# A change to a kernel

A Trainium2 kernel in raw Bass. Each change is traced through the code before it is run; then its result is given, and at the end why.

## The inputs

From the reference program:

~~~python
kernel_name = 'mk_decoder_postln_d4_seqx_r4_43de13'
~~~

The reference program's inputs, by name, type and shape:

~~~text
x: float32 [2, 1024, 256]
ctx_1024: float32 [2, 154, 256]
mask_1xSxS2_ff0: float32 [1, 1024, 154]
L0_attn_Wq: float32 [256, 256]
L0_attn_Wk: float32 [256, 256]
L0_attn_Wv: float32 [256, 256]
L0_attn_Wb: float32 [256, 4]
L0_attn_conv_q: float32 [256, 1, 4]
L0_attn_conv_k: float32 [256, 1, 4]
L0_attn_conv_v: float32 [256, 1, 4]
L0_attn_g: float32 [64]
L0_attn_Wo: float32 [256, 256]
L0_xattn_Wq: float32 [256, 256]
L0_xattn_bq: float32 [256]
L0_xattn_Wk: float32 [256, 16]
L0_xattn_bk: float32 [16]
L0_xattn_Wv: float32 [256, 16]
L0_xattn_bv: float32 [16]
L0_xattn_Wo: float32 [256, 256]
L0_xattn_bo: float32 [256]
L0_ffn_index_b: int32 [512]
L0_ffn_index_t: int32 [512]
L0_ffn_sw1: float32 [128, 256]
L0_ffn_sb1: float32 [128]
L0_ffn_sw2: float32 [128, 256]
L0_ffn_sb2: float32 [128]
L0_ffn_sw3: float32 [256, 128]
L0_ffn_sb3: float32 [256]
L0_ffn_s_ln_g: float32 [128]
L0_ffn_s_ln_b: float32 [128]
L0_ffn_sg_w: float32 [1, 256]
L0_ffn_sg_b: float32 [1]
L0_ffn_eg_w: float32 [8, 256]
L0_ffn_eg_b: float32 [8]
L0_ffn_exp_bias: float32 [8]
L0_ffn_ew1: float32 [8, 128, 256]
L0_ffn_eb1: float32 [8, 128]
L0_ffn_ew2: float32 [8, 128, 256]
L0_ffn_eb2: float32 [8, 128]
L0_ffn_ew3: float32 [8, 256, 128]
L0_ffn_eb3: float32 [8, 256]
L0_ffn_sel_ln_g: float32 [128]
L0_ffn_sel_ln_b: float32 [128]
L1_attn_W_dq: float32 [256, 64]
L1_attn_W_uq: float32 [64, 256]
L1_attn_q_ln_g: float32 [64]
L1_attn_q_ln_b: float32 [64]
L1_attn_W_dkv: float32 [256, 64]
L1_attn_W_ukv: float32 [64, 512]
L1_attn_kv_ln_g: float32 [64]
L1_attn_kv_ln_b: float32 [64]
L1_attn_W_o: float32 [256, 256]
L1_xattn_kernel_q: float32 [1, 1, 256, 256]
L1_xattn_kernel_k: float32 [1, 1, 256, 256]
L1_xattn_kernel_v: float32 [1, 1, 256, 256]
L1_xattn_bias_q: float32 [256]
L1_xattn_bias_k: float32 [256]
L1_xattn_bias_v: float32 [256]
L1_ffn_w_gate: float32 [1024, 256]
L1_ffn_w_up: float32 [1024, 256]
L1_ffn_w_down: float32 [256, 1024]
L2_attn_W_qkv: float32 [768, 256]
L2_attn_W_out: float32 [256, 256]
L2_xattn_Wq: float32 [256, 256]
L2_xattn_bq: float32 [256]
L2_xattn_Wk: float32 [256, 256]
L2_xattn_bk: float32 [256]
L2_xattn_Wv: float32 [256, 256]
L2_xattn_bv: float32 [256]
L2_xattn_Wo: float32 [256, 256]
L2_xattn_bo: float32 [256]
L2_ffn_wqkv: float32 [2, 256, 1536]
L2_ffn_q_scale: float32 [2, 64]
L2_ffn_k_scale: float32 [2, 64]
L2_ffn_wo: float32 [2, 512, 256]
L2_ffn_ln_g: float32 [2, 256]
L2_ffn_ln_b: float32 [2, 256]
L2_ffn_w1: float32 [2, 256, 1364]
L2_ffn_b1: float32 [2, 1364]
L2_ffn_w2: float32 [2, 682, 256]
L2_ffn_b2: float32 [2, 256]
L3_attn_W_in: float32 [256, 1024]
L3_attn_conv_w: float32 [512, 1, 4]
L3_attn_conv_b: float32 [512]
L3_attn_W_out: float32 [512, 256]
L3_xattn_Wq: float32 [256, 256]
L3_xattn_bq: float32 [256]
L3_xattn_Wkv: float32 [256, 512]
L3_xattn_bkv: float32 [512]
L3_xattn_Wo: float32 [256, 256]
L3_xattn_bo: float32 [256]
L3_ffn_Wg: float32 [8, 256]
L3_ffn_W1: float32 [8, 256, 1024]
L3_ffn_b1: float32 [8, 1024]
L3_ffn_W2: float32 [8, 1024, 256]
L3_ffn_b2: float32 [8, 256]
~~~

## The kernel

This version passes the check below. Parts that the changes do not touch are left out, as marked.

~~~python
from contextlib import ExitStack, contextmanager
import numpy as np
import concourse.bass as bass
from concourse import mybir
F32 = mybir.dt.float32
BF16 = mybir.dt.bfloat16
I32 = mybir.dt.int32
U32 = mybir.dt.uint32
ALU = mybir.AluOpType
ACT = mybir.ActivationFunctionType
AX = mybir.AxisListType.X
P = 128
B = 2
S = 1024
# ... lines 15 to 21 left out
CTX = 154
LN_EPS = 1e-5
NEG = -1e30
# ... lines 25 to 51 left out
def setup(nc, K, w):
    K.late_count += 16 * 2
    with phase(nc, K.sems, "loaded ones_set masks_set") as (block, s):
# ... lines 55 to 65 left out
        def _(pool):
# ... lines 67 to 86 left out
            select(K.above[:], ALU.is_ge, 0, [[-1, P]], 1, fill=NEG).then_inc(s["masks_set"], 1)
            select(K.below[:], ALU.is_ge, 0, [[1, P]], -1, fill=NEG).then_inc(s["masks_set"], 1)
            select(K.live_keys[:], ALU.is_ge, CTX - P - 1, [[0, 1]], -1, src=K.ones[:, 0:1]).then_inc(s["masks_set"], 1)
def finish(nc, K, wt, src, n_k, bias=None, relu=False, weights_at=None, w=None):
# ... lines 91 to 93 left out
    with ExitStack() as es, phase(nc, K.sems, names) as (block, s):
        st = sbuf(es, nc, "ln_stats", [P, NT, 9])
        warm = sbuf(es, nc, "warm", [P, 1])
        pair = lambda p: range(2 * p, 2 * p + 2)
# ... lines 98 to 140 left out
        def _(dve):
# ... lines 142 to 172 left out
            for t in pair(LAST):
                tok = K.Xtok[:, t, :]
                dve.tensor_scalar(tok, tok, st[:, t, 0:1], st[:, t, 8:9], ALU.subtract, ALU.mult).then_inc(s["last_tok_done"], 1)
            for t in pair(LAST):
# ... lines 177 to 183 left out
        def _(act):
            def normalise(p):
                act.wait_ge(s["recip_done"], p + 1)
                for t in pair(p):
                    tok = K.Xtok[:, t, :]
                    act.activation(tok, tok, ACT.Identity, bias=st[:, t, 2:3], scale=st[:, t, 8:9]).then_inc(s["tok_done"], 1)
            def copy(p):
                for t in pair(p):
# ... lines 192 to 205 left out
    K.cur = 1 - K.cur
def finish_features(nc, K, wt, src, n_k, bias, res):
    xo = K.XT[1 - K.cur]
    with ExitStack() as es, phase(nc, K.sems, "y_done sum_done turned stats_done std_done tok_done back_turned copied") as (block, s):
        rT = sbuf(es, nc, "rT", [P, 2, DC, BLK])
        st = sbuf(es, nc, "ln_stats", [P, NT, 9])
        pair = lambda p: range(2 * p, 2 * p + 2)
# ... lines 213 to 218 left out
        def _(pe):
# ... lines 220 to 225 left out
            def turn(p):
                if p >= 2:
                    pe.wait_ge(s["tok_done"], 2 * (p - 1))
                for t in pair(p):
# ... lines 230 to 233 left out
            def turn_back(p):
                for t in pair(p):
# ... lines 236 to 253 left out
        def _(dve):
# ... lines 255 to 258 left out
            def stats(p):
                dve.wait_ge(s["turned"], p + 1)
                for t in pair(p):
                    dve.bn_stats(st[:, t, 2:8], summed(t))
                dve.drain()
                for t in pair(p):
                    last = dve.bn_aggr(st[:, t, 0:2], st[:, t, 2:8])
                last.then_inc(s["stats_done"], 1)
            def normalise(p):
# ... lines 268 to 271 left out
                for t in pair(p):
# ... lines 273 to 285 left out
        def _(act):
            for p in range(NT // 2 + 1):
# ... lines 288 to 290 left out
                for t in pair(p - 1) if p > 0 else ():
# ... lines 292 to 295 left out
    K.cur = 1 - K.cur
def project(nc, K, es, n_m, n_k, wt, src, evac_act, evac_dve, n_blk=NB, loads=(), late=(), width=lambda j: BLK, weights_at=None):
    K.late_count += 16 * len(late)
    with phase(nc, K.sems, "loaded done act_out dve_out") as (block, s):
# ... lines 300 to 309 left out
        def _(pe):
# ... lines 311 to 313 left out
            for n, (m, j) in enumerate(steps):
# ... lines 315 to 320 left out
        def _(act):
# ... lines 322 to 324 left out
            for n, (m, j) in enumerate(steps):
# ... lines 326 to 329 left out
        def _(dve):
# ... lines 331 to 333 left out
            for n, (m, j) in enumerate(steps):
# ... lines 335 to 357 left out
def copy_to(dst, bias=None, relu=False):
# ... lines 359 to 361 left out
        return act.activation(dst(m, j), src, ACT.Relu if relu else ACT.Identity, bias=bias(m))
# ... lines 363 to 392 left out
def local_loads(K, w, l):
    pre = f"L2f{l}_"
    return ((early_L2_ffn(K), w[pre + "Wqkv"]), (K.tab[:], w["L2f_tab"]), (K.sc[:].rearrange("p i d -> p (i d)"), spread(w[pre + "s"])))
def early_loads(K, w, sublayer):
# ... lines 397 to 400 left out
        src = [w[pre + n] for n in ("Wq", "Wk", "Wv", "Wo", "bq", "bk", "bv")] + [spread(w[pre + "bo"])]
        return tuple(zip(early_cross(K), src))
    if sublayer is L0_ffn:
        own = slice(L0E * P, (L0E + 1) * P)
        return tuple(zip(early_L0_ffn(K), (w["L0f_W1"][:, :, own], w["L0f_W2"][:, :, own], w["L0f_b1"], w["L0f_b2"])))
# ... lines 406 to 411 left out
        src = [w["L2x_" + n] for n in ("Wq", "Wk", "Wv", "Wo", "bq", "bk")] + [spread(w["L2x_bv"]), spread(w["L2x_bo"])]
# ... lines 413 to 428 left out
def ctx_values(nc, K, V, Wv, bias_row, relu, live=True):
    with phase(nc, K.sems, "done summed") as (block, s):
        @block.tensor
        def _(pe):
            for n in range(2 * B):
                b, kt = divmod(n, 2)
# ... lines 435 to 438 left out
        def _(dve):
            for n in range(2 * B):
                b, kt = divmod(n, 2)
# ... lines 442 to 456 left out
def L1_xattn(nc, K, w):
    hold_ffn_weights(nc, K)
    with ExitStack() as es:
# ... lines 460 to 473 left out
        with phase(nc, K.sems, "done relued masked") as (block, s):
# ... lines 475 to 478 left out
            def _(pe):
                for n in range(2 * NB):
                    j, kt = divmod(n, 2)
# ... lines 482 to 486 left out
            def _(act):
                for n in range(2 * NB):
                    act.wait_ge(s["done"], n + 1)
                    j, kt = divmod(n, 2)
                    act.activation(ST[:, kt, j * BLK:(j + 1) * BLK], K.bank[n][:], ACT.Relu, scale=float(D) ** -0.5).then_inc(s["relued"], 1)
            @block.vector
            def _(dve):
                for n in range(2 * NB):
                    dve.wait_ge(s["relued"], n + 1)
                    j, kt = divmod(n, 2)
                    st = ST[:, kt, j * BLK:(j + 1) * BLK]
                    dve.tensor_tensor(st, st, maskT[:, kt, (j % 2) * BLK:(j % 2 + 1) * BLK], ALU.add)
        finish(nc, K, lambda k, t: V[:, t // (S // P), k, :], tile_of_block(ST), 2, relu=True)
HEADS = 16
HD = D // HEADS
HPC = P // HD
HK = HPC * CTX
PAIRS_C = HPC // 2
# ... lines 505 to 511 stand in the diff
def inner(ap, n):
    return ap.unsqueeze(2).broadcast_to((ap.shape[0], ap.shape[1], n))
def cross_attention(nc, K, w, pre, scale, alibi=False):
    with ExitStack() as es:
        Wq, Wk, Wv, Wo, bq, bk, bv, bo = early_cross(K)
        OT = K.XT[K.cur]
        with ExitStack() as inside:
            Vb = sbuf(inside, nc, "Vblocks", [P, DC, B, PKT, PAIRS_C, 2 * HD])
            Kb = sbuf(inside, nc, "Kblocks", [P, DC, B, HK])
            QT = sbuf(inside, nc, "QT", [P, DC, TOK])
            Pr = sbuf(inside, nc, "probs", [P, 2 * 2 * HK])
            sign = sbuf(inside, nc, "sign", [P, HPC])
            late = ()
            if alibi:
                rel = sbuf(inside, nc, "rel", [P, S // P, CTX])
                slopes = sbuf(inside, nc, "slopes", [P, HEADS])
                late = ((rel[:], w[pre + "rel"]), (slopes[:], spread(w[pre + "slopes"])))
            with ExitStack() as temp:
# ... lines 530 to 537 left out
                with phase(nc, K.sems, "spread turned out") as (block, s):
                    VbT = Pr[:].rearrange("p (n hk) -> p n hk", hk=HK)
                    @block.vector
                    def _(dve):
                        dve.tensor_scalar(sign[:], K.head_rows[:], -scale, None, ALU.mult)
                        for n in range(DC * B):
                            c, b = divmod(n, B)
                            dve.tensor_tensor(VbT[:, n, :].rearrange("p (h k) -> p h k", h=HPC), middle(VT[:, c, b * 256:b * 256 + CTX], HPC),
                                              inner(K.head_rows[:], CTX), ALU.mult).then_inc(s["spread"], 1)
                        dve.drain()
                        for n in range(DC * B):
                            c, b = divmod(n, B)
                            dve.tensor_tensor(Kb[:, c, b, :].rearrange("p (h k) -> p h k", h=HPC), middle(KT[:, c, b * 256:b * 256 + CTX], HPC),
                                              inner(sign[:], CTX), ALU.mult)
                    @block.tensor
                    def _(pe):
                        for n in range(DC * B):
                            pe.wait_ge(s["spread"], n + 1)
                            for i, r in enumerate(PAIR_ROWS):
                                if PKT * n + i >= 8:
                                    pe.wait_ge(s["out"], PKT * n + i - 7)
                                for g in range(PAIRS_C):
                                    last = pe.transpose(K.bank[(PKT * n + i) % 8][0:r, g * P:(g + 1) * P],
                                                        VbT[:, n, g * PK + i * P:g * PK + i * P + r], K.ident[:])
                                last.then_inc(s["turned"], 1)
                    @block.scalar
                    def _(act):
                        for n in range(DC * B):
                            c, b = divmod(n, B)
                            for i, r in enumerate(PAIR_ROWS):
                                act.wait_ge(s["turned"], PKT * n + i + 1)
                                for g in range(PAIRS_C):
                                    own = g * P + g * 2 * HD
                                    last = act.activation(Vb[0:r, c, b, i, g, :], K.bank[(PKT * n + i) % 8][0:r, own:own + 2 * HD], ACT.Copy)
                                last.then_inc(s["out"], 1)
            PT = sbuf(inside, nc, "probsT", [P, 2, PAIRS_C * PKT, P])
            stat = sbuf(inside, nc, "stat", [P, 2, 3, HPC])
            Rx = sbuf(inside, nc, "recip_spread", [P, 2, P])
            RT = sbuf(inside, nc, "recipT", [P, 2, P])
            if alibi:
                bias_of = sbuf(inside, nc, "alibi", [P, 2, HPC, CTX])
                arrive(nc, K)
            names = "biased recip_spread recip_turned scored min_done exp_done recip_done turned probs_out probs_out_act recip_out pv_done out"
            with phase(nc, K.sems, names) as (block, s):
# ... lines 582 to 584 left out
                sc = lambda n, g: K.bank[3 * (n % 2) + g]
# ... lines 586 to 588 left out
                def _(pool):
                    def bias(m):
                        if m >= 2:
                            pool.wait_ge(s["min_done"], 3 * B * (m - 1))
                        tt, c, _ = order[B * m]
                        pool.tensor_tensor(bias_of[:, m % 2], middle(rel[:, tt, :], HPC), inner(slopes[:, c * HPC:(c + 1) * HPC], CTX), ALU.mult).then_inc(s["biased"], 1)
                    if alibi:
                        bias(0)
                    for n in range(steps):
                        if alibi and n % B == 0 and n // B + 1 < steps // B:
                            bias(n // B + 1)
                        pool.wait_ge(s["recip_done"], n + 1)
                        if n >= 2:
                            pool.wait_ge(s["recip_turned"], n - 1)
                        pool.tensor_copy(Rx[:, n % 2, :].rearrange("p (h d) -> p h d", h=HPC), inner(st(n, 2), HD)).then_inc(s["recip_spread"], 1)
                @block.tensor
                def _(pe):
# ... lines 606 to 620 stand in the diff
                            pair, i = divmod(j, PKT)
                            r = PAIR_ROWS[i]
                            last = pe.transpose(sc(n, g)[0:r, (j % 4) * P:(j % 4 + 1) * P], probs(n)[:, pair * PK + i * P:pair * PK + i * P + r], K.ident[:])
                        last.then_inc(s["turned"], 1)
                    def values(n):
                        _, c, b = order[n]
                        if n >= 2:
                            pe.wait_ge(s["out"], n - 1)
                        pe.wait_ge(s["probs_out"], 2 * n + 2)
                        pe.wait_ge(s["probs_out_act"], n + 1)
                        for i, r in enumerate(PAIR_ROWS):
                            for g in range(PAIRS_C):
                                own = slice(2 * HD * g, 2 * HD * (g + 1))
                                last = pe.matmul(K.bank[6 + n % 2][own, 0:P], Vb[0:r, c, b, i, g, :], PT[0:r, n % 2, PKT * g + i, :],
                                                 start=(i == 0), stop=(i == PKT - 1), skip_group_check=True)
                        last.then_inc(s["pv_done"], 1)
                        pe.wait_ge(s["recip_spread"], n + 1)
                        pe.transpose(K.bank[6 + n % 2][:, P:2 * P], Rx[:, n % 2, :], K.ident[:]).then_inc(s["recip_turned"], 1)
                    scores(0)
                    for n in range(steps):
                        if n + 1 < steps:
                            scores(n + 1)
                        for g in range(3):
                            turn(n, g)
                        if n >= 1:
                            values(n - 1)
                    values(steps - 1)
                @block.vector
# ... lines 649 to 655 stand in the diff
                            if g == 0:
                                dve.wait_ge(s["biased"], n // B + 1)
                            for i, h in enumerate(heads):
                                ins = dve.tensor_tensor_reduce(probs(n)[:, h * CTX:(h + 1) * CTX], sc(n, g)[:, i * CTX:(i + 1) * CTX],
                                                               bias_of[:, (n // B) % 2, h, :], 1.0, -NEG, ALU.add, ALU.min, st(n, 0)[:, h:h + 1])
# ... lines 661 to 668 stand in the diff
                        dve.tensor_copy(PT[:, n % 2, 4 * g:4 * g + 4, :], sc(n, g)[:].rearrange("p (i k) -> p i k", i=4)).then_inc(s["probs_out"], 1)
                    def output(n):
# ... lines 671 to 681 stand in the diff
                        probs_out(n, 0)
                        probs_out(n, 2)
                        dve.wait_ge(s["exp_done"], 3 * n + 3)
                        if n >= 2:
                            dve.wait_ge(s["recip_spread"], n - 1)
                        dve.reciprocal(st(n, 2), st(n, 1)).then_inc(s["recip_done"], 1)
                        if n >= 2:
                            output(n - 2)
                    output(steps - 2)
                    output(steps - 1)
                @block.scalar
                def _(act):
                    def recip_out(n):
                        act.wait_ge(s["recip_turned"], n + 1)
                        if n >= 2:
                            act.wait_ge(s["out"], n - 1)
                        act.activation(RT[:, n % 2, :], K.bank[6 + n % 2][:, P:2 * P], ACT.Copy).then_inc(s["recip_out"], 1)
                    def probs_out(n):
                        act.wait_ge(s["turned"], 3 * n + 2)
                        if n >= 2:
                            act.wait_ge(s["pv_done"], n - 1)
                        act.activation(PT[:, n % 2, 4:8, :], sc(n, 1)[:].rearrange("p (i k) -> p i k", i=4), ACT.Copy).then_inc(s["probs_out_act"], 1)
                    for n in range(steps):
                        if n >= 2:
# ... lines 706 to 718 stand in the diff
                            if h == 3 and n >= 2:
                                recip_out(n - 2)
                    probs_out(steps - 1)
                    recip_out(steps - 2)
                    recip_out(steps - 1)
        if alibi:
            hold_experts(nc, K)
        finish(nc, K, lambda k, t: Wo[:, k, :], tile_of_block(OT), DC, bias=bo[:], w=w)
        K.experts_ahead = ()
def L0_xattn_layout(i):
    return {"L0x_Wq": rows(i["L0_xattn_Wq"]), "L0x_Wk": rows(np.tile(i["L0_xattn_Wk"], (1, HEADS))),
            "L0x_Wv": rows(np.tile(i["L0_xattn_Wv"], (1, HEADS))), "L0x_Wo": rows(i["L0_xattn_Wo"]),
            "L0x_bq": cols(i["L0_xattn_bq"]), "L0x_bk": cols(np.tile(i["L0_xattn_bk"], HEADS)),
            "L0x_bv": cols(np.tile(i["L0_xattn_bv"], HEADS)), "L0x_bo": np.asarray(i["L0_xattn_bo"])}
def L0_xattn(nc, K, w):
    cross_attention(nc, K, w, "L0x_", float(HD) ** -0.5)
def L3_xattn_layout(i):
    Wkv, bkv = np.asarray(i["L3_xattn_Wkv"]), np.asarray(i["L3_xattn_bkv"])
    rel = np.abs(np.arange(CTX)[None, :] - np.arange(S)[:, None] - (CTX - S)).astype(np.float32)
# ... lines 738 to 740 left out
def L3_xattn(nc, K, w):
    cross_attention(nc, K, w, "L3x_", float(HD) ** -0.5, True)
# ... lines 743 to 746 left out
def L2_xattn(nc, K, w):
    with ExitStack() as es:
# ... lines 749 to 758 left out
        scale = float(D) ** -0.5
        Pr = sbuf(es, nc, "probs", [P, 3, CTX])
        PT = sbuf(es, nc, "probsT", [P, 2, 2, BLK])
        low, total, recip = (sbuf(es, nc, n, [P, 4]) for n in ("low", "total", "recip"))
        score_bank = lambda t: K.bank[(0, 1, 6, 7)[t % 4]]
        with phase(nc, K.sems, "zeroed scored max_done exp_done recip_done normed turned probs_out pv_done out") as (block, s):
            @block.gpsimd
            def _(pool):
                pool.memset(PT[:, :, 1, :], 0.0).then_inc(s["zeroed"], 1)
            @block.tensor
            def _(pe):
                def score(t):
                    if t >= 4:
                        pe.wait_ge(s["exp_done"], t - 3)
                    for k in range(DC):
                        last = pe.matmul(score_bank(t)[:, 0:CTX], QT[:, k, t * P:(t + 1) * P], KT[:, k, (t // 8) * 256:(t // 8) * 256 + CTX],
                                         start=(k == 0), stop=(k == DC - 1))
                    last.then_inc(s["scored"], 1)
                def values(j, h):
                    pe.wait_ge(s["probs_out"], TPB * (j + 1))
                    if j >= 1:
                        pe.wait_ge(s["out"], DC * (j - 1) + h + 1)
                    for kt in range(2):
                        last = pe.matmul(K.bank[4 + h][:], V[:, j // 2, kt, h * P:(h + 1) * P], PT[:, j % 2, kt, :], start=(kt == 0), stop=(kt == 1))
# ... lines 783 to 785 left out
                for t in range(NT):
# ... lines 787 to 789 left out
                    if t >= 2:
                        pe.wait_ge(s["probs_out"], t - 1)
                    pe.transpose(K.bank[2 + t % 2][:, 0:P], Pr[:, t % 3, 0:P], K.ident[:])
                    pe.transpose(K.bank[2 + t % 2][0:CTX - P, P:2 * P], Pr[:, t % 3, P:CTX], K.ident[:]).then_inc(s["turned"], 1)
# ... lines 794 to 798 left out
            def _(dve):
                def maximum(t):
                    dve.wait_ge(s["scored"], t + 1)
                    if t >= 4:
                        dve.wait_ge(s["exp_done"], t - 3)
                    dve.reduce_max(low[:, t % 4:t % 4 + 1], score_bank(t)[:, 0:CTX], AX)
                    dve.drain()
                    dve.tensor_scalar(low[:, t % 4:t % 4 + 1], low[:, t % 4:t % 4 + 1], -scale, None, ALU.mult).then_inc(s["max_done"], 1)
# ... lines 807 to 823 left out
            def _(act):
                def exp(t):
# ... lines 826 to 830 left out
                    act.activation(Pr[:, t % 3, :], score_bank(t)[:, 0:CTX], ACT.Exp, bias=low[:, t % 4:t % 4 + 1], scale=scale,
                                   accum_out=total[:, t % 4:t % 4 + 1]).then_inc(s["exp_done"], 1)
# ... lines 833 to 835 left out
                for t in range(NT):
# ... lines 837 to 840 left out
                    cols_ = slice((t % TPB) * P, (t % TPB + 1) * P)
                    act.activation(PT[:, j % 2, 0, cols_], K.bank[2 + t % 2][:, 0:P], ACT.Copy)
                    act.activation(PT[0:CTX - P, j % 2, 1, cols_], K.bank[2 + t % 2][0:CTX - P, P:2 * P], ACT.Copy).then_inc(s["probs_out"], 1)
# ... lines 844 to 849 left out
        st = sbuf(es, nc, "ln_stats", [P, NT, 9])
# ... lines 851 to 884 left out
    K.cur = 1 - K.cur
# ... lines 886 to 891 left out
def L3_attn(nc, K, w):
    with ExitStack() as es:
        Wout = sbuf(es, nc, "Wout", [P, L3A_M, D])
        Y = sbuf(es, nc, "Y", [P, L3A_M, TOK])
        with ExitStack() as inside:
# ... lines 897 to 903 left out
            with phase(nc, K.sems, "padded done gated h_done tap0_done tap1_done tap2_done conv_done silu_done") as (block, s):
# ... lines 905 to 910 left out
                def _(pe):
                    for n, (m, j) in enumerate(steps):
# ... lines 913 to 924 left out
                def _(act):
# ... lines 926 to 934 left out
                    def tap0(n):
                        m, j = steps[n]
                        b, o = divmod(j * BLK, S)
# ... lines 938 to 940 left out
                        act.activation(acc[:, n % 6, :], H[:, m, b, o:o + BLK], ACT.Identity, scale=cw[:, m, 0:1], bias=cb[:, m:m + 1]).then_inc(s["tap0_done"], 1)
# ... lines 942 to 953 left out
                def _(dve):
                    def gate(n):
                        m, j = steps[n]
                        b, o = divmod(j * BLK, S)
                        dve.wait_ge(s["gated"], n + 1)
                        dve.tensor_tensor(H[:, m, b, TAPS - 1 + o:TAPS - 1 + o + BLK], K.bank[2 * (n % 4)][:], sg[:, n % 4, :], ALU.mult).then_inc(s["h_done"], 1)
                    def tap(n, i, before, after):
                        m, j = steps[n]
                        b, o = divmod(j * BLK, S)
# ... lines 963 to 1010 left out
    K.expert_life = ExitStack()
    K.expert_W1 = sbuf(K.expert_life, nc, "W1", [P, EXPERTS * EW])
    K.expert_W2 = None
    K.experts_ahead = tuple(range(EARLY_EXPERTS))
# ... lines 1015 to 1019 left out
def L3_ffn(nc, K, w):
# ... lines 1021 to 1027 left out
        K.experts_ahead = ()
    with ExitStack() as es:
# ... lines 1030 to 1045 left out
        with ExitStack() as inside, phase(nc, K.sems, names) as (block, s):
# ... lines 1047 to 1053 left out
            def _(pool):
                for k, tiles in enumerate(groups):
# ... lines 1056 to 1119 left out
def route_tokens(nc, K, w, xT, x_rows, W1, W2, b1, weights_in, slot, ew, token_at, w_at, Wg, gates_sum, left, ready):
    PAIRS = 2 * NT
    with ExitStack() as es:
# ... lines 1123 to 1128 left out
        at = left.take("p (t e) -> p t e", NT * 8, U32, e=8)
        atf = left.take("p (t e) -> p t e", NT * 8, e=8)
        one = left.take("p (i t e) -> p i t e", 2 * NT * EXPERTS, i=2, e=EXPERTS)
# ... lines 1132 to 1134 left out
        tiles = left.take("p (i e) -> p i e", 4 * EXPERTS, i=4)
# ... lines 1136 to 1142 left out
        with phase(nc, K.sems, names) as (block, s):
# ... lines 1144 to 1158 left out
            def _(pe):
# ... lines 1160 to 1163 left out
                ins.then_inc(s["scored"], 1)
# ... lines 1165 to 1174 left out
            def _(act):
                act.wait_ge(s["ready"], 1)
                act.activation(ew[:, 1, :], ew[:, 0, :], ACT.Exp).then_inc(s["exp_done"], 1)
            @block.vector
            def _(dve):
# ... lines 1180 to 1185 left out
                dve.wait_ge(s["scored"], 1)
# ... lines 1187 to 1391 left out
    K.held = ExitStack()
    K.held_W = [sbuf(K.held, nc, f"W{n}", [P, INNER * D // P]) for n in "gud"]
# ... lines 1394 to 1396 left out
def L1_ffn(nc, K, w):
# ... lines 1398 to 1406 left out
    W = K.held_W
    with ExitStack() as es:
# ... lines 1409 to 1415 left out
        with ExitStack() as inside:
# ... lines 1417 to 1419 left out
            with phase(nc, K.sems, "summed total scale_done rounded clipped constant quantised turned out") as (block, s):
                @block.scalar
                def _(act):
                    act.wait_ge(K.late, K.late_count)
                    for i in range(3):
                        act.activation(junk[:], W[i][:], ACT.Abs, accum_out=wsc[:, i, 0:1]).then_inc(s["summed"], 1)
                        act.drain()
                    act.wait_ge(s["constant"], 2)
                    for t in range(NT):
# ... lines 1429 to 1431 left out
                        if t in (4, 7, 10):
                            i = (t - 4) // 3
                            act.wait_ge(s["scale_done"], 1)
                            act.activation(W[i][:], W[i][:], ACT.Identity, bias=plus_round[:, 0:1], scale=wsc[:, i, 2:3]).then_inc(s["rounded"], 1)
# ... lines 1436 to 1497 left out
        both = lambda b: K.psum[:, b:b + 2, :].rearrange("p c n -> p (c n)")
        names = "gate_done up_done silu_done h_done unit_done scale_done stepped hq_done turned turned_out down_done down_out"
        with phase(nc, K.sems, names) as (block, s):
# ... lines 1501 to 1550 left out
            def _(act):
                def silu(t):
# ... lines 1553 to 1555 left out
                    act.activation(G[:, t % 2, :], both(6 * (t % 2)), ACT.Silu, scale=gate_scale[:, t:t + 1]).then_inc(s["silu_done"], 1)
                def step(t):
# ... lines 1558 to 1560 left out
                    act.activation(T[:, t % 2, :], H[:, t % 2, :], ACT.Identity, bias=plus_round[:, 0:1], scale=inv[:, t % 4:t % 4 + 1]).then_inc(s["stepped"], 1)
                def down_out(t):
                    act.wait_ge(s["down_done"], t + 1)
                    act.wait_ge(s["unit_done"], t + 1)
                    act.activation(r[:, t, :], K.bank[5][:, 0:D], ACT.Copy, scale=out_scale[:, t % 4:t % 4 + 1]).then_inc(s["down_out"], 1)
# ... lines 1566 to 1616 left out
    K.held = None
def L2_attn_layout(i):
    W = np.asarray(i["L2_attn_W_qkv"]).T
    return {"L2a_W": rows(W), "L2a_Wo": rows(np.asarray(i["L2_attn_W_out"]).T)}
def L2_attn(nc, K, w):
# ... lines 1622 to 1624 left out
    with ExitStack() as es:
        Wo = sbuf(es, nc, "Wo", [P, DC, D])
        OT = sbuf(es, nc, "OT", [P, DC, TOK])
        with ExitStack() as inside:
            W = early_L2_attn(K)
# ... lines 1630 to 1637 left out
            with ExitStack() as inn, phase(nc, K.sems, "done exp_done relu_done out same_set ones_zeroed") as (block, s):
# ... lines 1639 to 1654 left out
                def _(act):
                    for n in range(len(steps)):
# ... lines 1657 to 1659 left out
                        act.activation(ex[:, n % 2, :], K.bank[n % 8][:], ACT.Exp).then_inc(s["exp_done"], 1)
                        act.activation(re[:, n % 2, :], K.bank[n % 8][:], ACT.Relu).then_inc(s["relu_done"], 1)
                @block.vector
                def _(dve):
                    dve.tensor_copy(same[:, 0, :].rearrange("p (h d) -> p h d", d=HD), inner(K.head_rows[:], HD)).then_inc(s["same_set"], 1)
# ... lines 1665 to 1686 left out
            with phase(nc, K.sems, names) as (block, s):
# ... lines 1688 to 1690 left out
                def _(pe):
                    def prepare(n):
# ... lines 1693 to 1702 left out
                        for g, half in enumerate((slice(0, P // 2), slice(P // 2, P))):
                            pe.matmul(attn(n, g), KT[half, c, ts], Qh[half, n % 2, :, :], start=True, stop=True).then_inc(s["attn_done"], 1)
                    prepare(0)
                    for n in range(steps):
# ... lines 1707 to 1719 left out
                        for odd in range(2):
                            for i in range(2):
                                for g in range(HALF):
                                    own = slice(2 * HD * g, 2 * HD * (g + 1))
# ... lines 1724 to 1726 left out
                        pe.matmul(K.bank[4 + c][:, 0:2 * P], kv[:, n % 2, 0, :], kv[:, n % 2, 1:3, :], start=first, stop=True, skip_group_check=True).then_inc(s["updated"], 1)
# ... lines 1728 to 1746 left out
                def _(dve):
                    def output(n):
# ... lines 1749 to 1752 left out
                        dve.tensor_scalar(den[:], K.bank[3][:, P:2 * P], 1e-6 * float(HD) ** 0.5, None, ALU.max).then_inc(s["clamped"], 1)
# ... lines 1754 to 1835 left out
def feature_ln_rows(nc, K, J, n, halves_, src, dst, g, b, late=()):
# ... lines 1837 to 1917 left out
def L1_attn_values(nc, K, cT, ukv, V):
    with phase(nc, K.sems, "zeroed done act_out dve_out") as (block, s):
        heads = lambda ap, par: ap.rearrange("p c (g two d) -> p c g two d", two=2, d=HD)[:, :, :, par, :]
# ... lines 1921 to 1932 left out
        def _(act):
            act.wait_ge(s["zeroed"], 2)
            for t in range(0, NT, 2):
                act.wait_ge(s["done"], t + 1)
                act.activation(heads(V[:, 0, :, t, :], 0), heads(product(t), 0), ACT.Copy)
                act.activation(heads(V[:, 1, :, t, :], 1), heads(product(t), 1), ACT.Copy).then_inc(s["act_out"], 1)
        @block.vector
        def _(dve):
            dve.wait_ge(s["zeroed"], 2)
            for t in range(1, NT, 2):
                dve.wait_ge(s["done"], t + 1)
                dve.tensor_copy(heads(V[:, 0, :, t, :], 0), heads(product(t), 0))
                dve.tensor_copy(heads(V[:, 1, :, t, :], 1), heads(product(t), 1)).then_inc(s["dve_out"], 1)
def L1_attn(nc, K, w):
# ... lines 1947 to 1949 left out
    with ExitStack() as es:
        Wo = sbuf(es, nc, "Wo", [P, DC, D])
        with ExitStack() as inside:
# ... lines 1953 to 1957 left out
            scale = float(HD) ** -0.5
# ... lines 1959 to 1987 left out
            ROT, SLOTS = 3, 8
# ... lines 1989 to 1991 left out
            PT = sbuf(inside, nc, "probsT", [P, SLOTS, S])
# ... lines 1993 to 2001 left out
            with phase(nc, K.sems, names) as (block, s):
                sc = lambda i: K.psum[:, 2 * (i % 2):2 * (i % 2) + 2, :].rearrange("p b k -> p (b k)")
# ... lines 2004 to 2006 left out
                def _(pool):
                    def spread_queries(u):
                        c, b, q = units[u]
                        if u >= 2:
                            pool.wait_ge(s["scored"], (u - 1) * HPC)
                        t0 = b * S + q * P
                        if q >= TPB:
                            pool.tensor_tensor(Qht[:, u % 2], middle(Qt[:, c, b, (q - TPB) * P:(q - TPB + 1) * P], HPC), inner(sign[:], P), ALU.mult).then_inc(s["q_turned"], 1)
                        pool.tensor_tensor(Qh[:, u % 2], middle(QT[:, c, t0:t0 + P], HPC), inner(sign[:], P), ALU.mult).then_inc(s["q_spread"], 1)
                    spread_queries(0)
                    for u in range(U):
# ... lines 2018 to 2022 left out
                        pool.tensor_copy(Rx[:, u % 2, :].rearrange("p (h d) -> p h d", h=HPC), inner(rec[:, u % 2, :], HD)).then_inc(s["r_spread"], 1)
                @block.tensor
                def _(pe):
                    def score(i):
# ... lines 2027 to 2031 left out
                        if i >= 2:
                            pe.wait_ge(s["min_done"], i - 1)
                        if n <= BLK:
                            pe.matmul(sc(i)[:, 0:n], Qh[:, u % 2, h, :], KT[:, c, b * S:b * S + n], start=True, stop=False, skip_group_check=True)
                        else:
                            if i % HPC == 0:
                                pe.wait_ge(s["q_turned"], sum(1 for v in units[:u + 1] if v[2] >= TPB))
                            own, other = ((0, P // 2), (P // 2, P))[::1 if h < HPC // 2 else -1]
                            own, other = slice(*own), slice(*other)
# ... lines 2041 to 2043 left out
                        pe.matmul(sc(i)[:, n - P:n], K.identb[:], masked[:], start=False, stop=True, skip_group_check=True).then_inc(s["scored"], 1)
# ... lines 2045 to 2086 left out
                def _(dve):
                    def recip(u):
                        dve.wait_ge(s["exp_done"], (u + 1) * HPC)
# ... lines 2090 to 2097 left out
                    for i in range(N):
                        u, pos = divmod(i, HPC)
                        n = keys_of(i)
                        dve.wait_ge(s["scored"], i + 1)
                        if i >= ROT:
                            dve.wait_ge(s["turned"], i - ROT + 1)
                        if i >= 2:
                            dve.wait_ge(s["min_done"], i - 1)
                        dve.tensor_scalar(zero[:, i % 2, 0:n], sc(i)[:, 0:n], 0.0, -NEG, ALU.is_equal, ALU.mult)
                        dve.drain()
                        dve.tensor_tensor_reduce(Sc[:, i % ROT, 0:n], sc(i)[:, 0:n], zero[:, i % 2, 0:n], 1.0, -NEG, ALU.add, ALU.min,
                                                 low[:, i % ROT:i % ROT + 1]).then_inc(s["min_done"], 1)
# ... lines 2110 to 2116 left out
                def _(act):
                    def exp(i):
                        u, h = steps[i]
                        act.wait_ge(s["min_done"], i + 1)
# ... lines 2121 to 2123 left out
                        act.activation(p, p, ACT.Exp, bias=low[:, i % ROT:i % ROT + 1], scale=-1.0, accum_out=sums[:, u % 2, h:h + 1]).then_inc(s["exp_done"], 1)
# ... lines 2125 to 2130 left out
                    for i in range(N):
# ... lines 2132 to 2138 left out
                        act.activation(PT[:, i % SLOTS, 0:n], turned[:, 0:n], ACT.Copy).then_inc(s["pt_out"], 1)
# ... lines 2140 to 2164 left out
def finish_replaced(nc, K, src, wt, pool_of_rows, home):
# ... lines 2166 to 2168 left out
    with ExitStack() as es, phase(nc, K.sems, names) as (block, s):
        st = sbuf(es, nc, "ln_stats", [P, NT, 9])
        warm = sbuf(es, nc, "warm", [P, 1])
        pair = lambda p: range(2 * p, 2 * p + 2)
# ... lines 2173 to 2238 left out
        def _(act):
            def normalise(p):
                act.wait_ge(s["recip_done"], p + 1)
                for t in pair(p):
                    tok = K.Xtok[:, t, :]
                    act.activation(tok, tok, ACT.Identity, bias=st[:, t, 2:3], scale=st[:, t, 8:9]).then_inc(s["tok_done"], 1)
# ... lines 2245 to 2257 left out
    K.cur = 1 - K.cur
def L0_ffn(nc, K, w):
# ... lines 2260 to 2263 left out
    K.rows = None
    shared_W1, shared_W2, b1, b2 = early_L0_ffn(K)
    with ExitStack() as es:
# ... lines 2267 to 2276 left out
        with ExitStack() as inn:
# ... lines 2278 to 2292 left out
            with ExitStack() as ix, phase(nc, K.sems, "loaded counted index_done picked turned picked_out done silu_done z_done hit_done last_done found") as (block, s):
# ... lines 2294 to 2329 left out
                def _(pe):
# ... lines 2331 to 2336 left out
                    for p, n in enumerate(order):
# ... lines 2338 to 2349 left out
                        for part in range(2):
                            for k in range(DC):
                                own = (shared_W1, shared_W2)[part][:, k, :] if n >= L0E else (W1, W2)[part][:, k, n * P:(n + 1) * P]
# ... lines 2353 to 2370 left out
                def _(dve):
# ... lines 2372 to 2375 left out
                    def last_of(t):
                        dve.wait_ge(s["hit_done"], t + 1)
                        dve.reduce_max(last[:, t, 0:1], hit[:, t % 2, :], AX).then_inc(s["last_done"], 1)
# ... lines 2379 to 2412 left out
            with ExitStack() as gt, phase(nc, K.sems, "scored biased sigma_done ready weights_done") as (block, s):
                sc = sbuf(gt, nc, "scores", [P, PT4, L0E + 1])
# ... lines 2415 to 2420 left out
                def _(pe):
# ... lines 2422 to 2424 left out
                    ins.then_inc(s["scored"], 1)
                @block.vector
                def _(dve):
                    dve.wait_ge(s["scored"], 1)
                    dve.tensor_tensor(sc[:], K.bank[0][:, 0:16 * PT4].rearrange("p (q e) -> p q e", e=16)[:, :, 0:L0E + 1], middle(bg[:], PT4), ALU.add).then_inc(s["biased"], 1)
# ... lines 2430 to 2453 left out
                def _(act):
                    act.wait_ge(s["biased"], 1)
                    act.activation(sc[:], sc[:], ACT.Sigmoid).then_inc(s["sigma_done"], 1)
# ... lines 2457 to 2459 left out
        st = sbuf(es, nc, "ln_stats", [P, PT4, 9])
# ... lines 2461 to 2524 left out
def L0_attn(nc, K, w):
    xT = K.XT[K.cur]
    with ExitStack() as es:
# ... lines 2528 to 2530 left out
        with ExitStack() as q_life:
# ... lines 2532 to 2536 left out
            with ExitStack() as inn:
# ... lines 2538 to 2543 left out
                with phase(nc, K.sems, names) as (block, s):
# ... lines 2545 to 2598 left out
                    def _(act):
# ... lines 2600 to 2607 left out
                        for n in range(2 * NR + 2):
                            if n < 2 * NR:
# ... lines 2610 to 2618 left out
                                act.activation(acc[:, n % 3, :], raw[:, r % 2, i * BLK:(i + 1) * BLK], ACT.Copy, scale=cw[:, x, c, 0:1]).then_inc(s["tap0_done"], 1)
# ... lines 2620 to 2642 left out
            heads = lambda v: v.rearrange("p (h d) -> p h d", h=L0H)
            nr = sbuf(q_life, nc, "norms", [P, NT, 2 * L0H])
            with ExitStack() as inn:
# ... lines 2646 to 2649 left out
                M, MT, X = (sbuf(inn, nc, n, [P, 2, GT, CH]) for n in ("M", "M_T", "X"))
# ... lines 2651 to 2660 left out
                with phase(nc, K.sems, names) as (block, s):
# ... lines 2662 to 2664 left out
                    def _(pool):
                        for own in halves:
                            pool.tensor_copy(cmask[own, 0:LEVELS + 1, :], masks[own, :, own]).then_inc(s["masks_cut"], 1)
                            pool.tensor_copy(cmask[own, LEVELS + 1, :], K.ident[own, own]).then_inc(s["masks_cut"], 1)
# ... lines 2669 to 2861 left out
            PER = NT // B
# ... lines 2863 to 2903 left out
            with ExitStack() as inn, phase(nc, K.sems, "d_done rows_d_done dot_done dot_cut wd_done u_done qd_done rows_done rows_in0 rows_in1 o_done squared summed root recip scaled turned out") as (block, s):
# ... lines 2905 to 2913 left out
                def _(sp):
                    sp.wait_ge(s["rows_done"], 1)
                    for b in range(B):
                        sp.wait_ge(s["o_done"], (b + 1) * PER)
                        own = slice(b * PER, (b + 1) * PER)
# ... lines 2919 to 2938 left out
                def _(dve):
# ... lines 2940 to 2946 left out
                    def scale(g):
# ... lines 2948 to 3003 left out
LH, LHD = 8, 64
LM = LH * LHD // P
# ... lines 3006 to 3009 left out
def xpos_tables():
    f = np.float32
    half = np.arange(0, LHD, 2, dtype=f)
# ... lines 3013 to 3018 left out
    scale = np.power(base[None, :], power[:, None], dtype=f)
    scale = np.concatenate([scale, scale], axis=1)
# ... lines 3021 to 3029 left out
        two = lambda a, axis: np.concatenate([pad(a[..., :L2HID], axis, HIDP), pad(a[..., L2HID:], axis, HIDP)], axis=axis)
# ... lines 3031 to 3045 left out
def local_qkv(nc, K, tile_of, W, tab, QT, KT, V):
# ... lines 3047 to 3050 left out
    with ExitStack() as es, phase(nc, K.sems, "done squared ss_done root_done clamped r_ready crossed added normed turned t_out v_done v_out") as (block, s):
# ... lines 3052 to 3054 left out
        heads = lambda v: v.rearrange("p (h d) -> p h d", h=LH)
# ... lines 3056 to 3135 left out
def local_attention(nc, K, b, QT, KT, V, window_mask, OT):
    NTB = S // P
    HALVES = LM // 2
    with ExitStack() as es, phase(nc, K.sems, "scored min_done exp_done recip_done normed turned pt_out_even pt_out_odd pv_done out") as (block, s):
        Pr = sbuf(es, nc, "probs", [P, 2, LH, 2 * P])
        PT = sbuf(es, nc, "probsT", [P, 2, LM, 4 * P])
        stat = sbuf(es, nc, "stat", [P, 2, 3, LH])
        keys = lambda t: slice(0 if t else P, 2 * P)
# ... lines 3144 to 3149 left out
        def _(pe):
            def score(t, G):
# ... lines 3152 to 3154 left out
                for g in pairs_of(G):
                    for hh in range(2):
                        own = slice(hh * LHD, (hh + 1) * LHD)
# ... lines 3158 to 3249 left out
        def _(act):
            def exps(t, G):
# ... lines 3252 to 3255 left out
                for hh in range(2):
                    act.wait_ge(s["min_done"], 2 * (HALVES * t + G) + hh + 1)
                    for g in pairs_of(G):
                        h = 2 * g + hh
                        c0 = (g % 2) * 2 * P
                        act.activation(Pr[:, t % 2, h, ks], K.bank[2 * G + hh][:, c0 + ks.start:c0 + ks.stop], ACT.Exp, bias=stat[:, t % 2, 0, h:h + 1],
                                       scale=-1.0, accum_out=stat[:, t % 2, 1, h:h + 1]).then_inc(s["exp_done"], 1)
# ... lines 3263 to 3275 left out
def add_residual(nc, K, n_k, wt, src, bias, old, new, late=(), weights_at=None):
# ... lines 3277 to 3302 left out
def L2_ffn(nc, K, w):
    x0, x1 = K.XT[K.cur], K.XT[1 - K.cur]
    with ExitStack() as es:
# ... lines 3306 to 3310 left out
        for l in range(L2D):
            X = x0 if l == 0 else x1
            pre = f"L2f{l}_"
            with ExitStack() as att:
                OT = sbuf(att, nc, "OT", [P, LM, TOK])
                Wo = sbuf(att, nc, "Wo", [P, LM, D])
                with ExitStack() as inn:
                    W, tab, sc = early_L2_ffn(K), K.tab, K.sc
# ... lines 3319 to 3412 left out
def program(nc, w, out, first=0, last=12):
    with ExitStack() as es:
        K = Fixed()
        K.sems, K.cur = [], 0
        K.out, K.stored = out, nc.alloc_semaphore("stored")
        K.late, K.late_count = nc.alloc_semaphore("late_weights"), 0
        K.held = None
        K.expert_life, K.experts_ahead = None, ()
        K.weights_in = nc.alloc_semaphore("L3f_weights_in")
        K.rows, K.rows_out = None, nc.alloc_semaphore("rows_in_dram")
        row_pool = nc.dram_tensor("L0f_rows", [TOK + PICKED, D], F32, kind="Internal").ap()
        K.XT = [sbuf(es, nc, f"XT{i}", [P, DC, TOK])[:] for i in range(2)]
        K.Xtok = sbuf(es, nc, "Xtok", [P, NT, D])
        K.ctxT = sbuf(es, nc, "ctxT", [P, DC, B, 256])
        K.ones = sbuf(es, nc, "ones", [P, 8 * P])
        K.ident = sbuf(es, nc, "ident", [P, P])
        K.identb = sbuf(es, nc, "identb", [P, P], BF16)
        K.causal_T = sbuf(es, nc, "causal_T", [P, P])
        K.head_cols = sbuf(es, nc, "head_cols", [P, 8, P])
        K.head_rows = sbuf(es, nc, "head_rows", [P, 8])
        K.above = sbuf(es, nc, "above", [P, P], BF16)
        K.below = sbuf(es, nc, "below", [P, P], BF16)
        K.live_keys = sbuf(es, nc, "live_keys", [P, 1])
        K.eps = sbuf(es, nc, "eps", [P, 1])
        K.psum = es.enter_context(nc.psum_tensor("psum", [P, 8, BLK], F32))
        K.bank = [K.psum[:, i, :] for i in range(8)]
# ... lines 3439 to 3495 left out
~~~

## The check

Each version is built for the chip and then run in the instruction-level simulator with its race detector on. The run must end, and the outputs must be finite and agree with the reference within bounds. A version can fail by a data race, a semaphore race, a deadlock, NaN or inf, wrong values, a read of memory that it has not written, or a refusal by the build. The simulator fills memory that was never written with NaN and refuses most reads of bytes that still belong to an earlier tile.

## Change 1, to the kernel above

~~~diff
--- before.py
+++ after.py
@@ -505,7 +505,8 @@
 PK = 2 * CTX
 PKT = -(-PK // P)
 PAIR_ROWS = [min(P, PK - i * P) for i in range(PKT)]
-GROUPS = ((0, 1, 2), (4, 5, 6), (3, 7))
+GROUPS = ((0, 1, 2), (3, 4, 5), (6, 7))
+SCORE_ORDER = (0, 4, 6, 5, 2, 7, 3, 1)
 ALIBI_OFF = S - CTX
 def middle(ap, n):
     return ap.unsqueeze(1).broadcast_to((ap.shape[0], n, ap.shape[1]))
@@ -606,15 +607,16 @@
                     def scores(n):
                         _, c, b = order[n]
                         q = QT[:, c, token(n):token(n) + P]
-                        keys = Kb[:, c, b, :].rearrange("p (h k) -> p h k", h=HPC)
                         if n >= 2:
-                            pe.wait_ge(s["probs_out"], 2 * (n - 2) + 1)
+                            pe.wait_ge(s["probs_out"], 2 * (n - 1))
                             pe.wait_ge(s["probs_out_act"], n - 1)
-                        for g, half in ((0, slice(0, 64)), (1, slice(64, P))):
-                            pe.matmul(sc(n, g)[:, 0:3 * CTX], q[half, :], keys[half, 4 * g:4 * g + 3, :], start=True, stop=True).then_inc(s["scored"], 1)
-                        if n >= 2:
-                            pe.wait_ge(s["probs_out"], 2 * (n - 2) + 2)
-                        pe.matmul(sc(n, 2)[:, 0:2 * CTX], q, keys[:, 3::4, :], start=True, stop=True).then_inc(s["scored"], 1)
+                        for h in SCORE_ORDER:
+                            own = slice(2 * HD * (h // 2), 2 * HD * (h // 2 + 1))
+                            g, i = divmod(h, 3)
+                            ins = pe.matmul(sc(n, g)[:, i * CTX:(i + 1) * CTX], q[own, :], Kb[own, c, b, h * CTX:(h + 1) * CTX], start=True, stop=True,
+                                            skip_group_check=True)
+                            if h in (7, 3, 1):
+                                ins.then_inc(s["scored"], 1)
                     def turn(n, g):
                         pe.wait_ge(s["exp_done"], 3 * n + g + 1)
                         for j in range(4 * g, 4 * g + 4):
@@ -649,7 +651,7 @@
                 def _(dve):
                     def minima(n, g):
                         heads = GROUPS[g]
-                        dve.wait_ge(s["scored"], 3 * n + g + 1)
+                        dve.wait_ge(s["scored"], 3 * n + (3, 2, 1)[g])
                         if alibi:
                             if g == 0 and n >= 2:
                                 dve.wait_ge(s["turned"], 3 * (n - 1))
@@ -661,8 +663,7 @@
                         else:
                             if g == 0 and n >= 2:
                                 dve.wait_ge(s["exp_done"], 3 * (n - 1))
-                            own = st(n, 0)[:, 4 * g:4 * g + 3] if g < 2 else st(n, 0)[:, 3::4]
-                            ins = dve.tensor_reduce(own, sc(n, g)[:, 0:len(heads) * CTX].rearrange("p (h k) -> p h k", h=len(heads)), AX, ALU.min)
+                            ins = dve.tensor_reduce(st(n, 0)[:, 3 * g:3 * g + len(heads)], sc(n, g)[:, 0:len(heads) * CTX].rearrange("p (h k) -> p h k", h=len(heads)), AX, ALU.min)
                         ins.then_inc(s["min_done"], 1)
                     def probs_out(n, g):
                         dve.wait_ge(s["turned"], 3 * n + g + 1)
@@ -671,11 +672,11 @@
                         dve.wait_ge(s["pv_done"], n + 1)
                         dve.wait_ge(s["recip_out"], n + 1)
                         dve.tensor_tensor(OT[:, order[n][1], token(n):token(n) + P], K.bank[6 + n % 2][:, 0:P], RT[:, n % 2, :], ALU.mult).then_inc(s["out"], 1)
-                    for g in (0, 2, 1):
+                    for g in range(3):
                         minima(0, g)
                     for n in range(steps):
                         if n + 1 < steps:
-                            for g in (0, 2, 1):
+                            for g in range(3):
                                 minima(n + 1, g)
                         if n >= 2:
                             dve.wait_ge(s["pv_done"], n - 1)
@@ -706,13 +707,13 @@
                             act.wait_ge(s["turned"], 3 * (n - 1))
                             act.wait_ge(s["recip_done"], n - 1)
                         for h in range(HPC):
-                            if h in (0, 3, 4):
-                                act.wait_ge(s["min_done"], 3 * n + {0: 1, 3: 2, 4: 3}[h])
+                            if h % 3 == 0:
+                                act.wait_ge(s["min_done"], 3 * n + h // 3 + 1)
                             p = probs(n)[:, h * CTX:(h + 1) * CTX]
-                            g, i = next((g, heads.index(h)) for g, heads in enumerate(GROUPS) if h in heads)
+                            g, i = divmod(h, 3)
                             src = p if alibi else sc(n, g)[:, i * CTX:(i + 1) * CTX]
                             last = act.activation(p, src, ACT.Exp, bias=st(n, 0)[:, h:h + 1], scale=-1.0, accum_out=st(n, 1)[:, h:h + 1])
-                            if h in (3, 6, 7):
+                            if h in (2, 5, 7):
                                 last.then_inc(s["exp_done"], 1)
                             if h == 2 and n >= 1:
                                 probs_out(n - 1)
~~~

### Trace

1. The hunks.
- Hunk 1: `GROUPS` becomes `((0,1,2),(3,4,5),(6,7))`; new `SCORE_ORDER = (0,4,6,5,2,7,3,1)`.
- Hunk 2 (`scores`): three matmuls become eight, one per head, each with 32-partition operands `q[own, :]` and `Kb[own, c, b, ...]`. They write banks `sc(n, g)` at columns `i*CTX`. The `probs_out` waits merge into one; `scored` is incremented after heads 7, 3, 1.
- Hunk 3 (`minima`): the `scored` wait becomes `3n + (3,2,1)[g]`.
- Hunk 4: the reduce output becomes `st(n,0)[:, 3g:3g+len(heads)]`.
- Hunk 5: `minima` runs in order 0, 1, 2 instead of 0, 2, 1.
- Hunk 6 (ScalarE): `min_done` waits at h = 0, 3, 6; `g, i = divmod(h, 3)`; `exp_done` increments at h = 2, 5, 7 instead of 3, 6, 7.

2. Constants. The old `keys[half, 4g:4g+3]` with halves of 64 partitions, and `K.head_rows` of shape `[P, 8]`, give HPC = 8 and HD = 16. Then PAIRS_C = 4, PK = 308, PKT = 3, PAIR_ROWS = [128, 128, 52]. `PT` has 12 blocks, matching three groups of four transposes. Three heads take 462 columns, inside one 512-column bank.

3. Do the new matmuls compute the same scores? `Kb` is `KT` times `sign`, which is `head_rows` scaled, so head h's block is nonzero on that head's rows only. The lines that fill `head_rows` are left out. The old code used partitions 0–63 for heads 0–2 and 64–127 for heads 4–6, and `values` writes pair g to rows 32g..32g+32, so head h lies at 16h..16h+16. `own` is 32·(h//2)..+32, which contains it; the partner's rows are zero in that column block. `Kb` and `QT` are fully written earlier. The starts are 0, 32, 64 and 96, equal for both operands, which the Trainium skill page "TensorE: Matmul & The Clock Gate" lists as the legal tile positions.

4. Several `start=True` in one bank. Each matmul has `start=True, stop=True` on its own columns. A start clears bits and leaves data, and nothing accumulates, so earlier heads' scores survive.

5. Row tile and bank per matmul, for even n (odd n adds 3 to the bank):
- h0: row 0, bank 0
- h4: row 64, bank 1
- h6: row 96, bank 2
- h5: row 64, bank 1
- h2: row 32, bank 0
- h7: row 96, bank 2, increment
- h3: row 32, bank 1, increment
- h1: row 0, bank 0, increment

Do two different row tiles write one bank? Bank 0 is written by h0 (row 0), h2 (row 32) and h1 (row 0). Bank 1 is written by h4 and h5 (row 64) and h3 (row 32). Bank 2 has only row 96. Every output covers all 128 partitions, so all quadrants are shared. No wait or drain stands anywhere in the `for h in SCORE_ORDER` loop.

The Trainium skill page "PSUM — Partial Sum Buffer" states that different row tiles cannot access one bank at the same time, that software has to synchronise them, and that such writes raised the collision error when measured. Matmuls start and complete in program order, but those on distinct row tiles run concurrently.

Does the ordering separate the pairs anyway? h5 follows h4 on row 64 and h7 follows h6 on row 96, so the order appears built to space the writes. h2 is issued directly after h5, three matmuls after h0. h3 shares row 32 with h2, and h5 precedes h2. If matmuls on one row tile serialise, h0, h4, h6 form a first wave, h5, h2, h7 a second and h3, h1 a third, each wave on three distinct banks. With in-order starts, h5 starts after h4 ends, which is after h0 ends, so h2 follows h0. h3 starts after h2 ends, which is after h5 ends. h1 starts after h3 starts, so after h2 ends. That argument needs same-row serialisation as a completion fence, which the Trainium skill does not say. No semaphore orders h0 against h2, h5 against h3, or h2 against h1. The old code gave each row half its own bank and never had this pattern. The suspicion stays open as an unsynchronised bank conflict.

6. `scored` against `minima`. Value 3n+1 follows h7, with h6 earlier: bank 2 is complete, and g = 2 waits for it. Value 3n+2 follows h3: bank 1 is complete (h4, h5, h3). Value 3n+3 follows h1: bank 0 is complete. Since g = 0 runs first and waits for 3n+3, all eight matmuls have finished before any VectorE read. For n = 0 the waits are 3, 2, 1; for n = 5 they are 18, 17, 16.

7. Reuse of the score banks. `scores(n)` waits `probs_out >= 2(n-1)`: 2 for n = 2, both VectorE copies of step 0. It also waits `probs_out_act >= n-1`. This is the stronger of the old waits, placed earlier. Can it deadlock? `scores(2)` is issued after `turn(0, *)`. VectorE runs `minima(1, *)`, then `probs_out(0, 0)` and `probs_out(0, 2)`, which need `turned` 1 and 3. ScalarE's `probs_out(0)` sits at h = 2 of step 1 and needs `min_done` 4 and `turned` 2. All of these are reachable without `scores(2)`.

8. `min_done` against the exps. Increments 3n+1, 3n+2, 3n+3 now belong to g = 0, 1, 2, and ScalarE waits for them at h = 0, 3, 6. While ScalarE reads bank 0, VectorE reduces bank 1 or 2. The `st` columns are 0:3, 3:6 and 6:8, matching the heads. In the alibi branch `enumerate(heads)` gives i = h − 3g, which agrees with the matmul columns.

9. `exp_done` against `turn(n, g)`, which waits for 3n+g+1 and reads `probs` columns `pair*308 + i*128` onward.
- g = 0: j = 0, 1, 2 cover columns 0–308 (heads 0, 1); j = 3 covers 308–436, inside head 2 (308–462). The increment follows h = 2. It overwrites bank 0, whose readers h0–h2 are done.
- g = 1: j = 4 covers 436–564, j = 5 covers 564–616, j = 6 covers 616–744, j = 7 covers 744–872. Head 5 spans 770–924, so heads up to 5 are needed, and the increment follows h = 5. Bank 1's readers h3–h5 are done.
- g = 2: columns 872–1232, after h = 7.

The increments sit on the last activation of each group on ScalarE's strict FIFO queue. The count stays three per step, so `exp_done >= 3n+3` before `reciprocal` and `3(n-1)` in `minima` keep their meaning.

10. Unwritten PSUM. `probs_out` copies all 512 columns of a bank, while 52-row transposes leave rows 52–127 as they were. For bank 2, j = 8 has r = 52 at columns 0–128, which h6 wrote. j = 11 has r = 52 at columns 384–512, beyond the 308 score columns, exactly as the old `0:2*CTX` left it, and `values` reads only `PT[0:r]`. The written extents per bank are unchanged: 462, 462, 308.

11. Weighing. The counts, columns and cross-engine waits all close. One fault remains from step 5: matmuls from different row tiles write banks 0 and 1 with no semaphore between them, first h0 and h2 in `scores(0)`. The chosen order may keep them apart on the array, so a pass is a real possibility, and the builder could also object first. The forecast is a PSUM bank conflict reported as a race.

Verdict before the run: it fails with a data race (chance of passing: 42 in 100).

### Result

The version failed with a data race.

~~~text
PsumBankConflict: PSUM bank conflict (core 0): PE WRITE(psum) and the earlier PE WRITE(psum) both use PSUM bank 0, partitions 0-31, and nothing orders them: the earlier instruction is PE instruction #1089 and engine PE is only synchronized with PE instructions through #1088. PSUM collision: two Tensor Engine matmuls from different row tiles (stationary operands at SBUF partitions 0 and 32, tiling mode 32x128) write the same PSUM bank quadrant (partitions 0-127 and 0-127) without ordering. The PE array runs different row tiles of one tiling mode concurrently; on trn2 this is NRT error 1004 (PSUM_COLLISION) at 4 or more fp32 columns per matmul and silently wrong sums at 1-2 columns.
Prior Instruction I-3330 :  PE Matmult out=[dt.float32@psum_set:[[4096, 128], [1, 154]]] in=[dt.float32@Kblocks_2909_set:[[4928, 32], [1, 154]], dt.float32@QT_2910_set:[[4096, 32], [1, 128]]] start_tensor_calc=True stop_tensor_calc=True tile_size=(32, 128) tile_position=(0, 0) 
Current Instruction I-3334 :  PE Matmult out=[dt.float32@psum_set+308:[[4096, 128], [1, 154]]] in=[dt.float32@Kblocks_2909_set+158004:[[4928, 32], [1, 154]], dt.float32@QT_2910_set+131072:[[4096, 32], [1, 128]]] start_tensor_calc=True stop_tensor_calc=True tile_size=(32, 128) tile_position=(32, 0) 
~~~

## Trying a fix

Step 5 found it: prior I-3330 is h0 on row tile 0, current I-3334 is h2 on row tile 32, at bank 0 column 308. `SCORE_ORDER` set it off. Completion waits must order h0 before h2, h4 and h5 before h3, and h2 before h1.

~~~diff
--- before.py
+++ after.py
@@ -579,5 +579,5 @@
                 bias_of = sbuf(inside, nc, "alibi", [P, 2, HPC, CTX])
                 arrive(nc, K)
-            names = "biased recip_spread recip_turned scored min_done exp_done recip_done turned probs_out probs_out_act recip_out pv_done out"
+            names = "biased recip_spread recip_turned scored tile_done min_done exp_done recip_done turned probs_out probs_out_act recip_out pv_done out"
             with phase(nc, K.sems, names) as (block, s):
                 order = [(tt, c, b) for tt in range(S // P) for c in range(DC) for b in range(B)]
@@ -612,8 +612,12 @@
                             pe.wait_ge(s["probs_out_act"], n - 1)
                         for h in SCORE_ORDER:
+                            if h in (2, 3):
+                                pe.wait_ge(s["tile_done"], 2 * n + h - 1)
                             own = slice(2 * HD * (h // 2), 2 * HD * (h // 2 + 1))
                             g, i = divmod(h, 3)
                             ins = pe.matmul(sc(n, g)[:, i * CTX:(i + 1) * CTX], q[own, :], Kb[own, c, b, h * CTX:(h + 1) * CTX], start=True, stop=True,
                                             skip_group_check=True)
+                            if h in (0, 2):
+                                ins.then_inc(s["tile_done"], 1)
                             if h in (7, 3, 1):
                                 ins.then_inc(s["scored"], 1)
~~~

h2 waits for 2n+1, raised by h0. h3 waits for 2n+2, raised by h2, whose completion follows h4 and h5 in program order; h1 comes after that wait. Each next increment is issued after the preceding wait, so the counts neither race nor deadlock. The `scored` counts stay. The new risks are one more semaphore in the phase and a later fault that the first one hid; both look small. Chance of passing: 87 in 100.

The patched version passed the check.

The pass confirms that the two `tile_done` waits satisfy the race check and that all counts close; the patched version was not run on a chip. The patch cures the fault. It also holds h7, which shares no bank with h0, behind h2's wait. "`SCORE_ORDER` set it off" is false: `own` follows `h // 2` and the bank follows `divmod(h, 3)`, so banks 0 and 1 mix row tiles in any order. Neither wait was tested alone.

## Why change 1 failed

The rule, from the message and the Trainium skill page "PSUM — Partial Sum Buffer", which agree: matmuls from different row tiles of one tiling mode must not write one bank quadrant unless software orders them. Issue order is not such ordering. The original kernel gave each 64-row half its own bank, so it needed no wait here.

On a chip, overlap of such writes raises error 1004 at 154 columns. Whether heads 0 and 2 really overlap with heads 4, 6 and 5 between them is not settled and not run.

The trace in hindsight. Step 5 decided it by tabulating row tile against bank; step 11 named the reported pair, heads 0 and 2. Two counts in step 5 are false. The first is "three matmuls after h0": head 2 is the fourth after head 0, with three between. The second is "each wave on three distinct banks": the third wave, h3 and h1, has two matmuls on two banks.

The result settles two doubts: the build did not refuse, and the checker gives no credit for the spacing of `SCORE_ORDER`. The wave argument stays untested for the chip. The later pairs named in step 5 (h5 with h3, h2 with h1) were not reported; the patched version keeps them and puts a completion wait between the matmuls of each. Step 3 inferred the head layout from printed uses, since the lines that fill `head_rows` are left out; its statement that `QT` is fully written rests on left-out lines.

To carry over. When matmuls are narrowed to partition slices, list row tile against PSUM bank for each one. Two row tiles of one tiling mode in the same bank quadrant need separate banks or quadrants, or a wait for the earlier write's completion or an explicit drain between them; spacing them in issue order does not satisfy the race check.
